# A change to a kernel

A Trainium2 kernel in raw Bass. Each change is traced through the code before it is run; then its result is given, and at the end why.

## The inputs

From the reference program:

~~~python
kernel_name = 'mk_conv_preact_d4_conv_nhwc128_r2_472845'
~~~

The reference program's inputs, by name, type and shape:

~~~text
x: float32 [1, 192, 192, 64]
L0_conv_mask: float32 [1, 192, 192]
L0_conv_ln1_w: float32 [64]
L0_conv_ln1_b: float32 [64]
L0_conv_Wl: float32 [64, 64]
L0_conv_Wr: float32 [64, 64]
L0_conv_Wlg: float32 [64, 64]
L0_conv_Wrg: float32 [64, 64]
L0_conv_Wog: float32 [64, 64]
L0_conv_ln2_w: float32 [64]
L0_conv_ln2_b: float32 [64]
L0_conv_Wout: float32 [64, 64]
L1_conv_mask: float32 [1, 192, 192]
L1_conv_ln_in_w: float32 [64]
L1_conv_ln_in_b: float32 [64]
L1_conv_w_a_p: float32 [64, 64]
L1_conv_b_a_p: float32 [64]
L1_conv_w_a_g: float32 [64, 64]
L1_conv_b_a_g: float32 [64]
L1_conv_w_b_p: float32 [64, 64]
L1_conv_b_b_p: float32 [64]
L1_conv_w_b_g: float32 [64, 64]
L1_conv_b_b_g: float32 [64]
L1_conv_w_g: float32 [64, 64]
L1_conv_b_g: float32 [64]
L1_conv_ln_out_w: float32 [64]
L1_conv_ln_out_b: float32 [64]
L1_conv_w_o: float32 [64, 64]
L1_conv_b_o: float32 [64]
L2_conv_norm_a: float32 [64]
L2_conv_norm_b: float32 [64]
L2_conv_Wl: float32 [64, 64]
L2_conv_bl: float32 [64]
L2_conv_Wr: float32 [64, 64]
L2_conv_br: float32 [64]
L2_conv_Wlg: float32 [64, 64]
L2_conv_blg: float32 [64]
L2_conv_Wrg: float32 [64, 64]
L2_conv_brg: float32 [64]
L2_conv_Wog: float32 [64, 64]
L2_conv_bog: float32 [64]
L2_conv_on_a: float32 [64]
L2_conv_on_b: float32 [64]
L2_conv_Wo: float32 [64, 64]
L2_conv_bo: float32 [64]
L3_conv_mask: bool [1, 192]
L3_conv_W_lr: float32 [64, 256]
L3_conv_W_gate: float32 [64, 64]
L3_conv_ln_w: float32 [64]
L3_conv_ln_b: float32 [64]
L3_conv_W_out: float32 [64, 64]
~~~

## The kernel

This version passes the check below. Parts that the changes do not touch are left out, as marked.

~~~python
from contextlib import ExitStack
import concourse.bass as bass
from concourse import mybir
F32 = mybir.dt.float32
BF16 = mybir.dt.bfloat16
U8 = mybir.dt.uint8
ALU = mybir.AluOpType
ACT = mybir.ActivationFunctionType
P = 128
C = 64
N = 192
HALF = N // 2
ROWS = 2
TILE = ROWS * N
TILES = HALF // ROWS
TAIL = N - P
COLS = 3 * C
RING = 4
TURNS = TILES // RING
PAIRS = RING // 2
PIECES = 6
EARLY = 8
SUBS = ROWS * TILES
GROUP = 4
GROUPS = C // GROUP
CHUNKS = TILE // P
LAYERS = 4
GN_EPS = 1e-5
LN_EPS = 1e-5
LN_W, LN_B, GATE_B, LN2_W, LN2_B, OUT_B, NCOL = 0, 1, 2, 3, 4, 5, 6
K_CENTRE, K_GROUP, K_IDENT, K_SEL, NCONST = 0, 128, 256, 384, 386
HAS_LN = (True, True, True, False)
IN_PARTS = (False, True, True, True)
HAS_MASK = (True, True, False, True)
GATE_FIRST = (True, False, True, False)
RES_SLOT = (None, 48, 32, 32)
T_SCALE = (1.0, 1.0, 1.0 / N, 1.0)
def build_triangle_layers(nc, x_in, params, consts, mask3_k, mask3_row, x_out):
    scratch = nc.dram_tensor("x_scratch", [TILES, P, TILE], F32).ap()
    gate_dram = nc.dram_tensor("gate_scratch", [TILES, P, TILE], F32).ap()
    t_f32 = nc.dram_tensor("t_scratch", [C, N * N], F32).ap()
    t_bf16 = nc.dram_tensor("t_scratch_bf16", [C, N * N], BF16).ap()
    with ExitStack() as ctx:
        def sb(name, shape, dt=F32):
            return ctx.enter_context(nc.sbuf_tensor(name, shape, dt))
        def sem(name):
            return ctx.enter_context(nc.semaphore(name))
        def sems(name, n=RING):
            return [sem(f"{name}{i}") for i in range(n)]
        lr = sb("lr", [P, COLS * N])
        in_ring = sb("in_ring", [P, RING, TILE])
        gate_ring = sb("gate_ring", [P, RING, TILE])
        new_ring = sb("new_ring", [P, RING, TILE])
        cen = sb("cen", [P, RING, TILE])
        sq = sb("sq", [P, 2, TILE])
# ... lines 56 to 78 left out
        w_centre = sb("w_centre", [P, P])
# ... lines 80 to 88 left out
        ps = ctx.enter_context(nc.psum_tensor("ps", [P, 8, 512], F32))
# ... lines 90 to 105 left out
        consts_loaded, params_loaded = sem("consts_loaded"), sem("params_loaded")
        turned_stored = sems("turned_stored", 2)
        consts_ready, shift_ready, bias_mm, params_chain, params_ready = (
            sem("consts_ready"), sem("shift_ready"), sem("bias_mm"), sem("params_chain"), sem("params_ready"))
        mask_ready = sem("mask_ready")
        stats_done, gn_dve, gn_pe, gn_pool = sem("stats_done"), sem("gn_dve"), sem("gn_pe"), sem("gn_pool")
        a_z, a_cen, a_sq, a_var, a_ve, a_rstd, a_rb, a_bc, a_xn = (
            sem("a_" + s) for s in ("z", "cen", "sq", "var", "ve", "rstd", "rb", "bc", "xn"))
        a_hi, a_lo, a_sq_lo = sem("a_hi"), sem("a_lo"), sem("a_sq_lo")
        a_gate_mm, a_gate, a_proj, a_sig, a_free = (
            sem("a_" + s) for s in ("gate_mm", "gate", "proj", "sig", "free"))
        b1_mm, b1_main, b1_tail = sem("b1_mm"), sem("b1_main"), sem("b1_tail")
        b2_z, b2_cen, b2_sq, b2_var, b2_std, b2_rstd, b2_rb, b2_bc, b2_zn = (
            sem("b2_" + s) for s in ("z", "cen", "sq", "var", "std", "rstd", "rb", "bc", "zn"))
        b2_aff, b2_val, b2_out, b2_gated, b2_new, b2_turned = (
            sem("b2_" + s) for s in ("aff", "val", "out", "gated", "new", "turned"))
        def x_src(l):
            return x_in if l == 0 else scratch
        def x_dst(l):
            return x_out if l == LAYERS - 1 else scratch
        def lr_view(l):
            flat = lr[:, :].bitcast(BF16)[:, 0:COLS * N] if l == 0 else lr[:, :]
            return flat.rearrange("p (a r e) -> p a e r", r=N, e=2)
        turned = lr[:, 0:N * HALF].rearrange("p (j i) -> p j i", i=HALF)
        x_all = lr[:, COLS * N // 2:].rearrange("p (t f) -> p t f", f=TILE)
        def t_dram(l):
            return t_bf16 if l == 0 else t_f32
        def t_tiles(l, n):
            return t_dram(l).rearrange("c (h t f) -> h c t f", h=2, f=TILE)[:, :, bass.ds(n, 2), :]
        def column_parts(l, tile):
            if l != 2:
                return [tile]
            return [tile.rearrange("p (r h i) -> p h r i", h=2, r=ROWS)[:, h, :, :] for h in range(2)]
        def x_parts(l, tile):
            if l != 2:
                return [tile]
            return [tile.rearrange("p (h r i) -> p h r i", h=2, r=ROWS)[:, h, :, :] for h in range(2)]
        slots = lr[:, :].rearrange("p (a f) -> p a f", f=TILE)
        def residual_slot(l, n):
            return x_all[:, n, :] if l == 0 else slots[:, RES_SLOT[l] + n, :]
        def freed_slots(l, g):
            main, tail = (2 * g - C // 4, C // 4) if l == 1 else (2 * g, C // 2)
            pairs = [main] if main >= 0 else []
            if g % 2:
                pairs += [tail + g - 1] + ([C // 2 + g - 1] if l == 1 else [])
            return [n for n in pairs if n < TILES]
        def two_tiles(dram, n):
            return dram.rearrange("t p f -> p t f")[:, bass.ds(n, 2), :]
        def t_slots(l, s, count=1):
            if l == 0:
                return in_ring[:, s:s + count, :].bitcast(BF16)[:, :, 0:TILE]
            return in_ring[:, s:s + count, :]
        def plane_out(l, g):
            main = in_ring[:, 2 * g:2 * g + 2, :].rearrange("p a b -> p (a b)")
            tail = cen[:, g, :]
            if l == 0:
                main, tail = main.bitcast(BF16)[:, 0:GROUP * N], tail.bitcast(BF16)[:, 0:2 * N]
            return main.rearrange("p (d q) -> p d q", q=N), tail.rearrange("p (d q) -> p d q", q=N)
        def in_count(l):
            return 16 * TURNS * (l - 1)
        n_params = [4 + HAS_LN[l] + (1 if l < 2 else (2 if HAS_MASK[l] else 0)) for l in range(LAYERS)]
        def params_count(l):
            return 16 * sum(n_params[:l + 1])
        def gated_before(l):
            return sum(TILES for m in range(l) if not GATE_FIRST[m])
        def val_before(l):
            return sum(TILES for m in range(l) if GATE_FIRST[m])
        def parts_before(l):
            return sum(TILES for m in range(l) if IN_PARTS[m])
        def slot_free(eng, semaphore, value):
            if not (isinstance(value, int) and value <= 0):
                eng.wait_ge(semaphore, value)
        def over_tiles(eng, step, reach=RING):
            last = TURNS - reach // RING
            for s in range(RING):
                step(s, 0, s, TILES - 1 - s)
            with eng.Fori(1, last) as i:
                for s in range(RING):
                    step(i * RING + s, i, s, reach)
            for n in range(last * RING, TILES):
                step(n, n // RING, n % RING, TILES - 1 - n)
        block = ctx.enter_context(nc.Block())
        @block.sync
        def _(sp):
            sp.dma_start(k[:, :], consts).then_inc(consts_loaded, 16)
            def load_params(l):
                pr = params[l]
                sp.dma_start(w_proj, pr["w_proj"]).then_inc(params_loaded, 16)
                if HAS_LN[l]:
                    sp.dma_start(proj_bias, pr["proj_bias"]).then_inc(params_loaded, 16)
                for tile, name in ((w_gate, "w_gate"), (w_out, "w_out")):
                    sp.dma_start(tile[:, :], pr[name]).then_inc(params_loaded, 16)
                sp.dma_start(cols[:, l % 2, :], pr["cols"]).then_inc(params_loaded, 16)
                if "mask" in pr:
# ... lines 200 to 204 left out
            for q in range(PIECES):
                tiles = slice(q * TILES // PIECES, (q + 1) * TILES // PIECES)
                sp.dma_start(x_all[:, tiles, :], x_in.rearrange("t p f -> p t f")[:, tiles, :]).then_inc(x_loaded[q], 16)
            def phase_a(l):
                src, used = x_src(l), (a_z if HAS_LN[l] else a_xn)
                lead = RING if HAS_LN[l] else 2
                def load(n, s):
                    sp.dma_start(in_ring[:, s, :], src[n, :, :]).then_inc(in_loaded[s], 16)
                def step(n, i, s, ahead):
                    if l and ahead >= RING + lead:
                        sp.wait_ge(used, l * TILES + n + lead + 1)
                        load(n + lead + RING, (s + lead) % RING)
                    sp.wait_ge(a_gate, l * TILES + n + 1)
                    sp.dma_start(gate_dram[n, :, :], gate_ring[:, s, :]).then_inc(gate_stored[s], 16)
                if l:
                    for n in range(RING):
                        load(n, n)
                    for n in range(lead):
                        sp.wait_ge(used, l * TILES + n + 1)
                        load(RING + n, n)
                over_tiles(sp, step, 2 * RING)
            def phase_b1(l):
                dram = t_dram(l).rearrange("(g d) (i j) -> g i d j", d=GROUP, j=N)
                for g in range(GROUPS):
                    main, tail = plane_out(l, g % 2)
                    sp.wait_ge(b1_main, l * GROUPS + g + 1)
                    sp.dma_start(dram[g, 0:P, :, :], main).then_inc(planes_stored[g % 2], 16)
                    sp.wait_ge(b1_tail, l * GROUPS + g + 1)
                    for e in range(2):
                        sp.dma_start(dram[g, P:N, e::2, :], tail[TAIL * e:TAIL * e + TAIL, :, :])\
                            .then_inc(planes_stored[g % 2], 16)
                    for n in freed_slots(l, g) if l else []:
                        sp.dma_start(slots[:, RES_SLOT[l] + n:RES_SLOT[l] + n + 2, :], two_tiles(x_src(l), n))\
                            .then_inc(res_loaded, 16)
            def phase_b2(l):
# ... lines 240 to 244 left out
                def load_t(n, s):
                    for h in range(2):
                        sp.dma_start(t_slots(l, s, 2)[C * h:C * h + C, :, :], t_tiles(l, n)[h, :, :, :])\
                            .then_inc(t_loaded[s // 2], 16)
                def load_gate(n, s):
                    sp.dma_start(gate_ring[:, s:s + 2, :], two_tiles(gate_dram, n)).then_inc(gate_loaded[s // 2], 16)
                def gate_used(n):
                    if GATE_FIRST[l]:
                        sp.wait_ge(b2_val, val_before(l) + n + 1)
                    else:
                        sp.wait_ge(b2_gated, gated_before(l) + n + 1)
# ... lines 256 to 258 left out
                for n in range(0, RING, 2):
                    sp.wait_ge(b2_z, l * TILES + n + 2)
                    load_t(RING + n, n)
                def step(n, i, s, ahead):
                    if s % 2 == 0:
                        return
                    if ahead >= 2 * RING:
                        sp.wait_ge(b2_z, l * TILES + n + RING + 1)
                        load_t(n - 1 + 2 * RING, s - 1)
                    if ahead >= RING:
                        gate_used(n)
                        load_gate(n - 1 + RING, s - 1)
                    if l != 1:
                        sp.wait_ge(b2_new, l * TILES + n + 1)
                        sp.dma_start(two_tiles(dst, n - 1), new_ring[:, s - 1:s + 1, :])\
                            .then_inc(new_stored[s // 2], 16)
                over_tiles(sp, step, 2 * RING)
                if l == 1:
                    sp.wait_ge(b2_turned, TILES)
                    quarters = scratch.rearrange("t (h2 c) (h f) -> h h2 c t f", h2=2, h=2)
                    for part, tiles in enumerate((slice(0, EARLY), slice(EARLY, TILES))):
                        for h in range(2):
                            for h2 in range(2):
                                rows = turned[C * h:C * h + C, h2 * HALF:(h2 + 1) * HALF, :]
                                sp.dma_start(quarters[h, h2, :, tiles, :],
                                             rows.rearrange("p (t r) i -> p t (r i)", r=ROWS)[:, tiles, :])\
                                    .then_inc(turned_stored[part], 16)
                    sp.wait_ge(turned_stored[0], 16 * 4)
                else:
                    stores = sum(1 for m in range(l + 1) if m != 1)
                    for s in range(PAIRS):
                        sp.wait_ge(new_stored[s], stores * 16 * TURNS)
            for l in range(LAYERS):
                phase_a(l)
                sp.wait_ge(a_free, (l + 1) * SUBS + 2)
                if l + 1 < LAYERS:
                    load_params(l + 1)
                phase_b1(l)
                phase_b2(l)
        @block.tensor
        def _(pe):
            def params_biases(l):
                pe.wait_ge(params_loaded, params_count(l))
                pe.wait_ge(shift_ready, l + 1)
                if HAS_LN[l]:
                    nc.tensor.matmul(ps[:, 7, 0:512], shift_w[:, :], w_proj, start=True, stop=True)
                nc.tensor.matmul(ps[:, 6, 400:401], w_gate[:, :], shift_col[:, :], start=True, stop=True)
                nc.tensor.matmul(ps[:, 6, 402:403], w_out[:, :], cols[:, l % 2, LN2_B:LN2_B + 1],
                                 start=True, stop=True).then_inc(bias_mm, 1)
            def group_norm(l):
                pe.wait_ge(gn_dve, 7 * l + 1)
                nc.tensor.matmul(ps[:, 6, 0:1], k_group, mv[:, 0:1], start=True, stop=True).then_inc(gn_pe, 1)
                pe.wait_ge(gn_dve, 7 * l + 4)
                nc.tensor.matmul(ps[:, 6, 2:3], k_group, gn_q, start=True, stop=True).then_inc(gn_pe, 1)
                pe.wait_ge(gn_dve, 7 * l + 6)
                nc.tensor.matmul(ps[:, 6, 4:5], k_centre, gn_b, start=True, stop=True).then_inc(gn_pe, 1)
            def phase_a(l):
                base = l * TILES
                ln = HAS_LN[l]
                pe.wait_ge(gn_dve, 7 * (l + 1))
                pe.wait_ge(params_ready, l + 1)
                passes = ((0, 0), (1, 0), (0, 1)) if IN_PARTS[l] else ((0, 0),)
                def moving(part, s):
                    return xn_parts[:, s % 2, part, :] if IN_PARTS[l] else val[:, s % 2, :]
                def half(h):
                    return slice(C * h, C * h + C)
                def gate_weights(part):
                    return w_gate_parts[:, part, :] if IN_PARTS[l] else w_gate[:, :]
                def proj_weights(part, h):
                    return w_parts[half(h), part, :] if IN_PARTS[l] else w_whole[half(h), :]
                def centre(n, i, s):
                    if l:
                        pe.wait_ge(in_loaded[s], in_count(l) + 16 * (i + 1))
                    slot_free(pe, a_sq, base + n - 1)
                    slot_free(pe, a_ve, base + n - 1)
                    for z, x in zip(column_parts(l, ps[:, s % 2, 0:TILE]),
                                    x_parts(l, in_ring[:, s, :]) if l else [x_all[:, n, :]]):
                        mm = nc.tensor.matmul(z, w_centre[:, :], x, start=True, stop=True)
                    mm.then_inc(a_z, 1)
                def variance(n, s):
                    pe.wait_ge(a_sq_lo, base + n + 1)
                    for j in range(CHUNKS):
                        for part in (sq_high, sq_low):
                            mm = nc.tensor.matmul(ps[:, s % 2, TILE + 2 * j:TILE + 2 * j + 2],
                                                  part[:, s % 2, P * j:P * j + P], sel_bf[:, :],
                                                  start=part is sq_high, stop=part is sq_low)
                    mm.then_inc(a_var, 1)
                def spread(n, s):
                    pe.wait_ge(a_rb, base + n + 1)
                    slot_free(pe, a_xn, base + n)
                    for j in range(CHUNKS):
                        mm = nc.tensor.transpose(ps[:, 2, P * j:P * j + P], rb[:, s % 2, P * j:P * j + P], k_ident)
                    mm.then_inc(a_bc, 1)
                def gate(n, s):
                    if IN_PARTS[l]:
# ... lines 354 to 357 left out
                    for w, x in passes:
                        mm = nc.tensor.matmul(ps[:, 3, 0:TILE], gate_weights(w), moving(x, s),
                                              start=(w, x) == passes[0], stop=(w, x) == passes[-1])
                    mm.then_inc(a_gate_mm, 1)
                def project(n, s, r):
                    m = ROWS * n + r
                    if r == 0 or not ln:
                        pe.wait_ge(a_free, l * SUBS + m + 1)
                    banks = [ps[:, 4 + 2 * r + h, 0:2 * COLS].rearrange("p (v c) -> p v c", v=2) for h in range(2)]
# ... lines 367 to 389 left out
                    else:
                        narrow()
                        mm = wide()
                    mm.then_inc(a_proj, 1)
                def step(n, i, s, ahead):
                    gate(n, s)
                    if ln and ahead >= 1:
                        spread(n + 1, (s + 1) % RING)
                    project(n, s, 0)
                    project(n, s, 1)
                    if ln and ahead >= 4:
                        centre(n + 4, i + 1, s)
                    if ln and ahead >= 3:
                        variance(n + 3, (s + 3) % RING)
# ... lines 404 to 413 left out
            def keep_clock(bank, count):
                for _ in range(count):
                    nc.tensor.matmul(ps[:, bank, 0:TILE], k_centre, k[:, 0:TILE], start=True, stop=True)
            def phase_b1(l):
                v = lr_view(l)
                pe.wait_ge(a_free, (l + 1) * SUBS + 2)
                def main_lr(d):
                    return v[:, d // 2, d % 2, :], v[:, (C + d) // 2, d % 2, :]
                def tail_lr(d):
                    rows, e = slice(TAIL * (d % 2), TAIL * (d % 2) + TAIL), d // 2 % 2
                    return v[rows, (2 * C + d // 2) // 2, e, :], v[rows, (2 * C + C // 2 + d // 2) // 2, e, :]
                def wide(part, g, b, first, last):
                    for i in range(GROUP):
                        left, right = part(GROUP * g + i)
                        mm = nc.tensor.matmul(ps[:, b + i % 2, N * (i // 2):N * (i // 2) + N], left[:, 0:P], right,
                                              start=first and i < 2, stop=last and i >= 2, skip_group_check=True)
                    return mm
                def narrow(part, g, b, first, last):
                    for i in range(GROUP):
                        left, right = part(GROUP * g + i)
                        half = slice(TAIL * (i % 2), TAIL * (i % 2) + TAIL)
                        mm = nc.tensor.matmul(ps[half, b + 2, N * (i // 2):N * (i // 2) + N], left[:, P:N], right,
                                              start=first and i < 2, stop=last and i >= 2, skip_group_check=True)
                    return mm
                for g in range(GROUPS):
                    if g == GROUPS // 2 and l + 1 < LAYERS:
                        params_biases(l + 1)
                    b = 3 * (g % 2)
                    if g >= 2:
                        pe.wait_ge(b1_main, l * GROUPS + g - 1)
                        pe.wait_ge(b1_tail, l * GROUPS + g - 1)
                    if g % 2 == 0:
                        wide(main_lr, g, b, True, False)
                        narrow(main_lr, g, b, True, False)
                        narrow(tail_lr, g, b, False, True)
                        mm = wide(tail_lr, g, b, False, True)
                    else:
                        wide(tail_lr, g, b, True, False)
                        narrow(tail_lr, g, b, True, False)
                        narrow(main_lr, g, b, False, True)
                        mm = wide(main_lr, g, b, False, True)
                    mm.then_inc(b1_mm, 1)
            def phase_b2(l):
                base = l * TILES
                w_c = centre_bf[:, :] if l == 0 else k_centre
                def centre(n, i, s):
                    pe.wait_ge(t_loaded[s // 2], 32 * (l * TURNS + i + 1))
                    slot_free(pe, b2_sq, base + n - 1)
                    nc.tensor.matmul(ps[:, s % 2, 0:TILE], w_c, t_slots(l, s)[:, 0, :],
                                     start=True, stop=True).then_inc(b2_z, 1)
                def variance(n, s):
                    pe.wait_ge(b2_sq, base + n + 1)
                    slot_free(pe, b2_std, base + n - 1)
                    for j in range(CHUNKS):
                        mm = nc.tensor.matmul(ps[:, 6 + s % 2, 2 * j:2 * j + 2],
                                              sq[:, s % 2, P * j:P * j + P], k_sel, start=True, stop=True)
                    mm.then_inc(b2_var, 1)
                def spread(n, s):
                    pe.wait_ge(b2_rb, base + n + 1)
                    slot_free(pe, b2_zn, base + n - 1)
                    for j in range(CHUNKS):
                        mm = nc.tensor.transpose(ps[:, 2 + s % 2, P * j:P * j + P], rb[:, s % 2, P * j:P * j + P],
                                                 k_ident)
                    mm.then_inc(b2_bc, 1)
                def out(n, s):
                    if GATE_FIRST[l]:
# ... lines 480 to 491 left out
                lead = 0 if GATE_FIRST[l] else 1
                def step(n, i, s, ahead):
                    if ahead >= 3:
                        variance(n + 3, (s + 3) % RING)
                    if ahead >= 5:
                        centre(n + 5, i + (s + 5) // RING, (s + 5) % RING)
                    if ahead >= 2:
                        spread(n + 2, (s + 2) % RING)
                    if ahead >= lead:
                        out(n + lead, (s + lead) % RING)
# ... lines 502 to 529 left out
        def _(act):
            def phase_a(l):
                base = l * TILES
                ln = HAS_LN[l]
                act.wait_ge(gn_dve, 7 * (l + 1))
                act.wait_ge(params_ready, l + 1)
                def centred(n, s):
                    act.wait_ge(a_z, base + n + 1)
                    slot_free(act, a_xn, base + n - RING + 1)
                    slot_free(act, a_var, base + n - 1)
                    nc.scalar.activation(cen[:, s, :], ps[:, s % 2, 0:TILE], ACT.Identity, bias=gn_cb)\
                        .then_inc(a_cen, 1)
                    nc.scalar.activation(sq[:, s % 2, :], ps[:, s % 2, 0:TILE], ACT.Square, bias=gn_cb)\
                        .then_inc(a_sq, 1)
                def plain(n, i, s):
                    act.wait_ge(in_loaded[s], in_count(l) + 16 * (i + 1))
                    slot_free(act, a_lo, parts_before(l) + n - 1)
                    nc.scalar.activation(xn[:, s % 2, :], in_ring[:, s, :], ACT.Identity, bias=gn_b, scale=gn_a)\
                        .then_inc(a_xn, 1)
                def gate(n, i, s):
                    act.wait_ge(a_gate_mm, base + n + 1)
                    slot_free(act, gate_stored[s], 16 * (l * TURNS + i))
                    nc.scalar.activation(gate_ring[:, s, :], ps[:, 3, 0:TILE], ACT.Sigmoid, bias=gate_bias[:, 0:1])\
                        .then_inc(a_gate, 1)
                def sigmoids(n, s, r):
                    m = ROWS * n + r
                    act.wait_ge(a_proj, l * SUBS + m + 1)
                    act.wait_ge(a_free, l * SUBS + m + 1)
                    nc.scalar.activation(act_out[:, r, :].rearrange("p (h c) -> p h c", h=2),
                                         ps[:, 4 + 2 * r:6 + 2 * r, COLS:2 * COLS], ACT.Sigmoid).then_inc(a_sig, 1)
                def high(n, s):
                    act.wait_ge(a_xn, base + n + 1)
                    slot_free(act, a_proj, l * SUBS + ROWS * (n - 1))
                    out = xn_parts[:, s % 2, 0, :] if IN_PARTS[l] else val[:, s % 2, :]
                    nc.scalar.activation(out, xn[:, s % 2, :], ACT.Copy, bias=1.0 if ln else 0.0).then_inc(a_hi, 1)
                def step(n, i, s, ahead):
                    gate(n, i, s)
                    if not ln and ahead >= 1:
                        high(n + 1, (s + 1) % RING)
                    if not ln and ahead >= 2:
                        plain(n + 2, i + (s + 2) // RING, (s + 2) % RING)
                    if ln and ahead >= 1:
                        high(n + 1, (s + 1) % RING)
                    sigmoids(n, s, 0)
                    sigmoids(n, s, 1)
                    if ln and ahead >= 4:
                        centred(n + 4, s)
                if ln:
                    centred(0, 0)
                    centred(1, 1)
                    centred(2, 2)
                    centred(3, 3)
                    high(0, 0)
                else:
                    plain(0, 0, 0)
                    high(0, 0)
                    plain(1, 0, 1)
                over_tiles(act, step)
            def phase_b1(l):
                for g in range(GROUPS):
                    main, _ = plane_out(l, g % 2)
                    act.wait_ge(b1_mm, l * GROUPS + g + 1)
                    if g >= 2:
                        act.wait_ge(planes_stored[g % 2], 48 * (l * (GROUPS // 2) + g // 2))
                    b = 3 * (g % 2)
                    nc.scalar.activation(main.rearrange("p (a e) q -> p e a q", e=2),
                                         ps[:, b:b + 2, 0:2 * N].rearrange("p e (a q) -> p e a q", q=N),
                                         ACT.Copy).then_inc(b1_main, 1)
            def phase_b2(l):
                base = l * TILES
                def centred(n, s):
                    act.wait_ge(b2_z, base + n + 1)
                    slot_free(act, b2_zn, base + n - RING + 1)
                    slot_free(act, b2_var, base + n - 1)
                    nc.scalar.activation(cen[:, s, :], ps[:, s % 2, 0:TILE], ACT.Copy, scale=T_SCALE[l])\
                        .then_inc(b2_cen, 1)
                    nc.scalar.activation(sq[:, s % 2, :], ps[:, s % 2, 0:TILE], ACT.Square, scale=T_SCALE[l])\
                        .then_inc(b2_sq, 1)
                def deviation(n, s):
                    act.wait_ge(b2_var, base + n + 1)
                    slot_free(act, b2_rstd, base + n - 1)
                    nc.scalar.activation(ve[:, s % 2, :], ps[:, 6 + s % 2, 0:2 * CHUNKS], ACT.Sqrt,
                                         bias=eps_col[:, :]).then_inc(b2_std, 1)
                def spread(n, s):
                    act.wait_ge(b2_rstd, base + n + 1)
                    slot_free(act, b2_bc, base + n - 1)
                    nc.scalar.activation(rb[:, s % 2, :].rearrange("p (a c) -> p a c", c=C),
                                         rstd[:, s % 2, :].rearrange("p (a o) -> p a o", o=1)
                                         .broadcast_to([P, 2 * CHUNKS, C]), ACT.Copy).then_inc(b2_rb, 1)
                def affine(n, s):
                    act.wait_ge(b2_zn, base + n + 1)
                    slot_free(act, b2_val, val_before(l) + n - 1)
                    nc.scalar.activation(act_out[:, s % 2, :], xn[:, s % 2, :], ACT.Identity,
                                         bias=cols[:, l % 2, LN2_B:LN2_B + 1],
                                         scale=cols[:, l % 2, LN2_W:LN2_W + 1]).then_inc(b2_aff, 1)
                def turn(n, s):
                    act.wait_ge(b2_new, base + n + 1)
                    nc.scalar.activation(turned[:, :, bass.ds(ROWS * n, ROWS)].rearrange("p j i -> p i j"),
                                         new_ring[:, s, :].rearrange("p (r j) -> p r j", r=ROWS),
                                         ACT.Copy).then_inc(b2_turned, 1)
                def step(n, i, s, ahead):
                    if ahead >= 2:
                        spread(n + 2, (s + 2) % RING)
                    if GATE_FIRST[l] and ahead >= 1:
                        affine(n + 1, (s + 1) % RING)
                    if ahead >= 3:
                        deviation(n + 3, (s + 3) % RING)
                    if l == 1 and not (isinstance(n, int) and n == 0):
                        turn(n - 1, (s - 1) % RING)
                    if ahead >= 5:
                        centred(n + 5, (s + 5) % RING)
                nc.scalar.activation(root_table[:, :], eps_col[:, :], ACT.Sqrt)
                centred(0, 0)
                centred(1, 1)
                deviation(0, 0)
                centred(2, 2)
                deviation(1, 1)
                spread(0, 0)
                centred(3, 3)
                spread(1, 1)
                deviation(2, 2)
                centred(4, 0)
                if GATE_FIRST[l]:
                    affine(0, 0)
                over_tiles(act, step, 2 * RING)
                if l == 1:
                    turn(TILES - 1, RING - 1)
            for l in range(LAYERS):
                phase_a(l)
                phase_b1(l)
                phase_b2(l)
        @block.vector
        def _(dve):
            dve.sem_inc(a_free, 2)
            dve.wait_ge(consts_loaded, 16)
            nc.vector.memset(averager[:, :], 1 / P)
            nc.vector.memset(eps_col[:, :], LN_EPS)
            nc.vector.tensor_copy(sel_bf[:, :], k_sel)
            nc.vector.tensor_copy(centre_bf[:, :], k_centre).then_inc(consts_ready, 1)
            chain = [0]
            def link(ins):
                chain[0] += 1
                ins.then_inc(params_chain, 1)
                dve.wait_ge(params_chain, chain[0])
            def params_shift(l):
# ... lines 675 to 678 left out
                if HAS_LN[l]:
                    link(nc.vector.tensor_tensor(shift_col[:, :], c[:, LN_B:LN_B + 1], c[:, LN_W:LN_W + 1], ALU.subtract))
                    nc.vector.tensor_scalar(shift_w[:, :], averager[:, :], shift_col[:, :], None, ALU.mult)\
                        .then_inc(shift_ready, 1)
                else:
                    nc.vector.memset(shift_col[:, :], 0.0).then_inc(shift_ready, 1)
            def params_scaled(l):
# ... lines 686 to 707 left out
                else:
                    nc.vector.tensor_tensor(out_bias[:, l % 2:l % 2 + 1], ps[:, 6, 402:403], c[:, OUT_B:OUT_B + 1], ALU.add)
                    nc.vector.tensor_scalar(w_out_s[:, l % 2, :], w_out[:, :], c[:, LN2_W:LN2_W + 1], None,
                                            ALU.mult).then_inc(params_ready, 1)
            def group_norm(l):
# ... lines 713 to 719 left out
                dve.wait_ge(gn_dve, b + 3)
                nc.vector.scalar_tensor_tensor(gn_q, gn_dev, gn_dev, mv[:, 1:2], ALU.mult, ALU.add).then_inc(gn_dve, 1)
                dve.wait_ge(gn_pe, 3 * l + 2)
                nc.vector.tensor_scalar(gn_ve, ps[:, 6, 2:3], GN_EPS, None, ALU.add).then_inc(gn_dve, 1)
                dve.wait_ge(gn_pool, l + 1)
                nc.vector.tensor_scalar(gn_b, gn_mean, gn_a, -1.0, ALU.mult, ALU.mult).then_inc(gn_dve, 1)
                nc.vector.tensor_scalar(w_centre[:, :], k_centre, gn_a, None, ALU.mult)
                dve.wait_ge(gn_pe, 3 * l + 3)
                nc.vector.tensor_copy(gn_cb, ps[:, 6, 4:5]).then_inc(gn_dve, 1)
            def phase_a(l):
                base = l * TILES
                ln = HAS_LN[l]
                out5 = lr_view(l).rearrange("p a e (h r) -> p h a e r", h=2)
                mask4 = mask[:, :, :].rearrange("p t (h r) -> p t h r", h=2)
                if l:
                    dve.wait_ge(b1_mm, l * GROUPS)
                if l == 2:
                    for part in range(2):
                        dve.wait_ge(turned_stored[part], 16 * 4)
                def square_low(n, s):
                    dve.wait_ge(a_sq, base + n + 1)
                    nc.vector.tensor_tensor(sq_low[:, s % 2, :], sq[:, s % 2, :], sq_high[:, s % 2, :], ALU.subtract).then_inc(a_sq_lo, 1)
                def var_eps(n, s):
                    dve.wait_ge(a_var, base + n + 1)
                    slot_free(dve, a_rstd, base + n - 1)
                    nc.vector.tensor_scalar(ve[:, s % 2, :], ps[:, s % 2, TILE:TILE + 2 * CHUNKS], LN_EPS, None,
                                            ALU.add).then_inc(a_ve, 1)
                def normalise(n, s):
                    dve.wait_ge(a_bc, base + n + 1)
                    dve.wait_ge(a_cen, base + n + 1)
                    if IN_PARTS[l]:
                        slot_free(dve, a_lo, parts_before(l) + n - 1)
                    else:
                        slot_free(dve, a_hi, base + n - 1)
                    nc.vector.tensor_tensor(xn[:, s % 2, :], ps[:, 2, 0:TILE], cen[:, s, :], ALU.mult)\
                        .then_inc(a_xn, 1)
                def low(n, s):
                    dve.wait_ge(a_hi, base + n + 1)
                    nc.vector.scalar_tensor_tensor(xn_parts[:, s % 2, 1, :], xn[:, s % 2, :], 1.0 if ln else 0.0,
                                                   xn_parts[:, s % 2, 0, :], ALU.add, ALU.subtract).then_inc(a_lo, 1)
                def glu(n, r):
                    m = ROWS * n + r
                    dve.wait_ge(a_sig, l * SUBS + m + 1)
                    sig = act_out[:, r, :].rearrange("p (h c) -> p h c", h=2)
                    if HAS_MASK[l]:
                        for h in range(2):
                            for t, (lo, hi) in enumerate(((0, P), (P, COLS))):
                                ins = nc.vector.scalar_tensor_tensor(
# ... lines 768 to 770 left out
                                    sig[:, h, lo:hi].rearrange("p (a e) -> p a e", e=2), ALU.mult, ALU.mult)
                        ins.then_inc(a_free, 1)
                    else:
                        nc.vector.tensor_tensor(
                            out5[:, :, :, :, m],
                            ps[:, 4 + 2 * r:6 + 2 * r, 0:COLS].rearrange("p h (a e) -> p h a e", e=2),
                            sig.rearrange("p h (a e) -> p h a e", e=2), ALU.mult).then_inc(a_free, 1)
                def step(n, i, s, ahead):
                    if not (isinstance(n, int) and n == 0):
                        glu(n - 1, 1)
                    if ln and ahead >= 2:
                        var_eps(n + 2, (s + 2) % RING)
                    if ln and ahead >= 1:
                        normalise(n + 1, (s + 1) % RING)
                    if ln and ahead >= 3:
                        square_low(n + 3, (s + 3) % RING)
                    if IN_PARTS[l] and ahead >= 1:
                        low(n + 1, (s + 1) % RING)
                    glu(n, 0)
# ... lines 790 to 800 left out
            def phase_b1(l):
                for g in range(GROUPS):
                    if g == GROUPS // 4 and l + 1 < LAYERS:
                        params_shift(l + 1)
                    if g == GROUPS // 2 + 1 and l + 1 < LAYERS:
                        params_scaled(l + 1)
                    _, tail = plane_out(l, g % 2)
                    dve.wait_ge(b1_mm, l * GROUPS + g + 1)
                    if g >= 2:
                        dve.wait_ge(planes_stored[g % 2], 48 * (l * (GROUPS // 2) + g // 2))
                    nc.vector.tensor_copy(tail, ps[:, 3 * (g % 2) + 2, 0:2 * N].rearrange("p (a q) -> p a q", q=N))\
                        .then_inc(b1_tail, 1)
            def phase_b2(l):
                base = l * TILES
                def inverse(n, s):
                    dve.wait_ge(b2_std, base + n + 1)
                    slot_free(dve, b2_rb, base + n - 1)
                    nc.vector.reciprocal(rstd[:, s % 2, :], ve[:, s % 2, :]).then_inc(b2_rstd, 1)
                def normalise(n, s):
                    dve.wait_ge(b2_bc, base + n + 1)
                    dve.wait_ge(b2_cen, base + n + 1)
                    if GATE_FIRST[l]:
                        slot_free(dve, b2_aff, val_before(l) + n - 1)
                    else:
                        slot_free(dve, b2_out, base + n - 1)
                    nc.vector.tensor_tensor(xn[:, s % 2, :], ps[:, 2 + s % 2, 0:TILE], cen[:, s, :], ALU.mult)\
                        .then_inc(b2_zn, 1)
                def finish(n, i, s):
                    bias = out_bias[:, l % 2:l % 2 + 1]
                    dve.wait_ge(b2_out, base + n + 1)
                    if GATE_FIRST[l]:
                        res = x_parts(l, residual_slot(l, n))
                        slot_free(dve, new_stored[s // 2], 16 * (l // 2 * TURNS + i))
                        for new, out, x in zip(column_parts(l, new_ring[:, s, :]),
                                                 column_parts(l, ps[:, 4 + s % 2, 0:TILE]), res):
                            ins = nc.vector.scalar_tensor_tensor(new, out, bias, x, ALU.add, ALU.add)
                        ins.then_inc(b2_new, 1)
                    else:
                        dve.wait_ge(gate_loaded[s // 2], 16 * (l * TURNS + i + 1))
                        slot_free(dve, b2_new, base + n - 1)
                        nc.vector.scalar_tensor_tensor(val[:, s % 2, :], ps[:, 4 + s % 2, 0:TILE], bias,
                                                       gate_ring[:, s, :], ALU.add, ALU.mult).then_inc(b2_gated, 1)
                def statistics(n, s):
                    dve.wait_ge(b2_new, base + n + 1)
                    nc.vector.bn_stats(stats[:, n, :], new_ring[:, s, :]).then_inc(stats_done, 1)
                lead = 0 if GATE_FIRST[l] else 1
                def step(n, i, s, ahead):
                    if ahead >= 3:
                        inverse(n + 3, (s + 3) % RING)
                    if ahead >= 2:
                        normalise(n + 2, (s + 2) % RING)
                    if not (isinstance(n, int) and n == 0) and l + 1 < LAYERS:
                        statistics(n - 1, (s - 1) % RING)
                    if ahead >= lead:
                        finish(n + lead, i + (s + lead) // RING, (s + lead) % RING)
# ... lines 856 to 869 left out
            for q in range(PIECES):
                dve.wait_ge(x_loaded[q], 16)
                with dve.Fori(q * TURNS // PIECES, (q + 1) * TURNS // PIECES) as i:
                    for s in range(RING):
                        n = i * RING + s
                        nc.vector.bn_stats(stats[:, n, :], x_all[:, n, :]).then_inc(stats_done, 1)
            group_norm(0)
            for l in range(LAYERS):
# ... lines 878 to 883 left out
        def _(pool):
# ... lines 885 to 888 left out
            def group_norm(l):
                pool.wait_ge(gn_dve, 7 * l + 5)
                nc.gpsimd.tensor_tensor(gn_a, gn_ve, half_col[:, 0:1], ALU.pow).then_inc(gn_pool, 1)
            def phase_a(l):
                base = l * TILES
                ln = HAS_LN[l]
                def inverse(n, s):
                    pool.wait_ge(a_ve, base + n + 1)
                    slot_free(pool, a_rb, base + n - 1)
                    nc.gpsimd.tensor_tensor(rstd[:, s % 2, :], ve[:, s % 2, :], half_col[:, :], ALU.pow)\
                        .then_inc(a_rstd, 1)
                def spread(n, s):
                    pool.wait_ge(a_rstd, base + n + 1)
                    slot_free(pool, a_bc, base + n - 1)
                    nc.gpsimd.tensor_tensor(rb[:, s % 2, :].rearrange("p (a c) -> p a c", c=C),
                                            rstd[:, s % 2, :].rearrange("p (a o) -> p a o", o=1)
                                            .broadcast_to([P, 2 * CHUNKS, C]),
                                            one_col[:, :].rearrange("p (a o) -> p a o", o=1)
                                            .broadcast_to([P, 2 * CHUNKS, C]), ALU.mult).then_inc(a_rb, 1)
                def step(n, i, s, ahead):
                    if ahead >= 2:
                        inverse(n + 2, (s + 2) % RING)
                        spread(n + 2, (s + 2) % RING)
                if ln:
                    inverse(0, 0)
                    spread(0, 0)
                    inverse(1, 1)
                    spread(1, 1)
                    over_tiles(pool, step)
            def phase_b2(l):
# ... lines 919 to 925 left out
                def residual(n, i, s):
# ... lines 927 to 932 left out
                    nc.gpsimd.tensor_tensor(new_ring[:, s, :], val[:, s % 2, :], residual_slot(l, n), ALU.add)\
                        .then_inc(b2_new, 1)
                def step(n, i, s, ahead):
                    if not GATE_FIRST[l]:
                        residual(n, i, s)
                    elif ahead >= 1:
                        gated(n + 1, i + (s + 1) // RING, (s + 1) % RING)
# ... lines 940 to 953 left out
    part = np.arange(P)
# ... lines 955 to 961 left out
def kernel(**inputs):
# ... lines 963 to 966 left out
    def to_tiles(x):
        return np.ascontiguousarray(x.reshape(2, TILES, ROWS, N, C).transpose(1, 0, 4, 2, 3)).reshape(TILES, P, TILE)
    def blocks(w):
        out = np.zeros((P, P), np.float32)
        out[:C, :C] = w
        out[C:, C:] = w
        return out
    def params(l, left, right, left_g, right_g, gate, out, bias, ln, ln2, gate_b, out_b):
        values, gates = np.concatenate([left, right], 1), np.concatenate([left_g, right_g], 1)
        tails = [[np.concatenate([a[..., e::2], b[..., e::2]], -1) for a, b in ((left, right), (left_g, right_g))]
# ... lines 977 to 985 left out
    def mask_tiles(m):
        mt = m.reshape(N, N).T
        return np.stack([mt[:P], np.concatenate([mt[P:], mt[P:]], 0)], 1)
# ... lines 989 to 1009 left out
    def dram_in(name, array):
        arrays[name] = np.ascontiguousarray(array)
        return nc.dram_tensor(name, array.shape, mybir.dt.from_np(array.dtype), kind="ExternalInput").ap()
# ... lines 1013 to 1017 left out
    out_ap = nc.dram_tensor("out", (TILES, P, TILE), F32, kind="ExternalOutput").ap()
# ... lines 1019 to 1023 left out
~~~

## The check

Each version is built for the chip and then run in the instruction-level simulator with its race detector on. The run must end, and the outputs must be finite and agree with the reference within bounds. A version can fail by a data race, a semaphore race, a deadlock, NaN or inf, wrong values, a read of memory that it has not written, or a refusal by the build. The simulator fills memory that was never written with NaN and refuses most reads of bytes that still belong to an earlier tile.

## Change 1, to the kernel above

~~~diff
--- before.py
+++ after.py
@@ -20,6 +20,7 @@
 PAIRS = RING // 2
 PIECES = 6
 EARLY = 8
+SHARE = 12
 SUBS = ROWS * TILES
 GROUP = 4
 GROUPS = C // GROUP
@@ -33,6 +34,7 @@
 IN_PARTS = (False, True, True, True)
 HAS_MASK = (True, True, False, True)
 GATE_FIRST = (True, False, True, False)
+TURN_CUTS = (0, 24, 40, TILES)
 RES_SLOT = (None, 48, 32, 32)
 T_SCALE = (1.0, 1.0, 1.0 / N, 1.0)
 def build_triangle_layers(nc, x_in, params, consts, mask3_k, mask3_row, x_out):
@@ -126,20 +128,14 @@
         def lr_view(l):
             flat = lr[:, :].bitcast(BF16)[:, 0:COLS * N] if l == 0 else lr[:, :]
             return flat.rearrange("p (a r e) -> p a e r", r=N, e=2)
-        turned = lr[:, 0:N * HALF].rearrange("p (j i) -> p j i", i=HALF)
+        def turned(q):
+            first, behind = ROWS * TURN_CUTS[q], ROWS * TURN_CUTS[q + 1]
+            return lr[:, N * first:N * behind].rearrange("p (j i) -> p j i", i=behind - first)
         x_all = lr[:, COLS * N // 2:].rearrange("p (t f) -> p t f", f=TILE)
         def t_dram(l):
             return t_bf16 if l == 0 else t_f32
         def t_tiles(l, n):
             return t_dram(l).rearrange("c (h t f) -> h c t f", h=2, f=TILE)[:, :, bass.ds(n, 2), :]
-        def column_parts(l, tile):
-            if l != 2:
-                return [tile]
-            return [tile.rearrange("p (r h i) -> p h r i", h=2, r=ROWS)[:, h, :, :] for h in range(2)]
-        def x_parts(l, tile):
-            if l != 2:
-                return [tile]
-            return [tile.rearrange("p (h r i) -> p h r i", h=2, r=ROWS)[:, h, :, :] for h in range(2)]
         slots = lr[:, :].rearrange("p (a f) -> p a f", f=TILE)
         def residual_slot(l, n):
             return x_all[:, n, :] if l == 0 else slots[:, RES_SLOT[l] + n, :]
@@ -175,13 +171,19 @@
         def slot_free(eng, semaphore, value):
             if not (isinstance(value, int) and value <= 0):
                 eng.wait_ge(semaphore, value)
-        def over_tiles(eng, step, reach=RING):
+        def over_tiles(eng, step, reach=RING, cut=None, later=None):
             last = TURNS - reach // RING
             for s in range(RING):
                 step(s, 0, s, TILES - 1 - s)
-            with eng.Fori(1, last) as i:
+            if cut:
+                with eng.Fori(1, cut) as i:
+                    for s in range(RING):
+                        step(i * RING + s, i, s, reach)
+                for n in range(cut * RING, (cut + 1) * RING):
+                    step(n, cut, n % RING, TILES - 1 - n)
+            with eng.Fori(cut + 1 if cut else 1, last) as i:
                 for s in range(RING):
-                    step(i * RING + s, i, s, reach)
+                    (later or step)(i * RING + s, i, s, reach)
             for n in range(last * RING, TILES):
                 step(n, n // RING, n % RING, TILES - 1 - n)
         block = ctx.enter_context(nc.Block())
@@ -272,18 +274,34 @@
                         sp.wait_ge(b2_new, l * TILES + n + 1)
                         sp.dma_start(two_tiles(dst, n - 1), new_ring[:, s - 1:s + 1, :])\
                             .then_inc(new_stored[s // 2], 16)
-                over_tiles(sp, step, 2 * RING)
+                rows_out = scratch.rearrange("t (h2 c) (r h i) -> h h2 r c t i", h2=2, r=ROWS, h=2)
+                def store_turned(q, tiles, part):
+                    for h in range(2):
+                        for h2 in range(2):
+                            rows = turned(q)[C * h:C * h + C, h2 * HALF:(h2 + 1) * HALF, :]
+                            for r in range(ROWS):
+                                sp.dma_start(rows_out[h, h2, r, :, tiles, ROWS * TURN_CUTS[q]:ROWS * TURN_CUTS[q + 1]],
+                                             rows.rearrange("p (t r) i -> p r t i", r=ROWS)[:, r, tiles, :])\
+                                    .then_inc(turned_stored[part], 16)
+                def step_and_store(n, i, s, ahead):
+                    step(n, i, s, ahead)
+                    if isinstance(n, int) and s == RING - 1 and n >= TURN_CUTS[1]:
+                        q, share = (0, i - TURN_CUTS[1] // RING) if n < TURN_CUTS[2] else (1, 2 * (i - TURN_CUTS[2] // RING))
+                        sp.wait_ge(b2_turned, TURN_CUTS[q + 1])
+                        for k in range(share, share + 1 + q):
+                            store_turned(q, slice(SHARE * k, SHARE * k + SHARE), 0)
                 if l == 1:
+                    for n in range(RING):
+                        step(n, 0, n, TILES - 1 - n)
+                    with sp.Fori(1, TURN_CUTS[1] // RING) as i:
+                        for s in range(RING):
+                            step(i * RING + s, i, s, 2 * RING)
+                    for n in range(TURN_CUTS[1], TILES):
+                        step_and_store(n, n // RING, n % RING, TILES - 1 - n)
                     sp.wait_ge(b2_turned, TILES)
-                    quarters = scratch.rearrange("t (h2 c) (h f) -> h h2 c t f", h2=2, h=2)
                     for part, tiles in enumerate((slice(0, EARLY), slice(EARLY, TILES))):
-                        for h in range(2):
-                            for h2 in range(2):
-                                rows = turned[C * h:C * h + C, h2 * HALF:(h2 + 1) * HALF, :]
-                                sp.dma_start(quarters[h, h2, :, tiles, :],
-                                             rows.rearrange("p (t r) i -> p t (r i)", r=ROWS)[:, tiles, :])\
-                                    .then_inc(turned_stored[part], 16)
-                    sp.wait_ge(turned_stored[0], 16 * 4)
+                        store_turned(2, tiles, part)
+                    sp.wait_ge(turned_stored[0], 16 * 8 * (2 * TILES // SHARE + 1))
                 else:
                     stores = sum(1 for m in range(l + 1) if m != 1)
                     for s in range(PAIRS):
@@ -331,10 +349,8 @@
                         pe.wait_ge(in_loaded[s], in_count(l) + 16 * (i + 1))
                     slot_free(pe, a_sq, base + n - 1)
                     slot_free(pe, a_ve, base + n - 1)
-                    for z, x in zip(column_parts(l, ps[:, s % 2, 0:TILE]),
-                                    x_parts(l, in_ring[:, s, :]) if l else [x_all[:, n, :]]):
-                        mm = nc.tensor.matmul(z, w_centre[:, :], x, start=True, stop=True)
-                    mm.then_inc(a_z, 1)
+                    nc.tensor.matmul(ps[:, s % 2, 0:TILE], w_centre[:, :], in_ring[:, s, :] if l else x_all[:, n, :],
+                                     start=True, stop=True).then_inc(a_z, 1)
                 def variance(n, s):
                     pe.wait_ge(a_sq_lo, base + n + 1)
                     for j in range(CHUNKS):
@@ -622,12 +638,14 @@
                     nc.scalar.activation(act_out[:, s % 2, :], xn[:, s % 2, :], ACT.Identity,
                                          bias=cols[:, l % 2, LN2_B:LN2_B + 1],
                                          scale=cols[:, l % 2, LN2_W:LN2_W + 1]).then_inc(b2_aff, 1)
-                def turn(n, s):
+                def turn(n, s, q):
                     act.wait_ge(b2_new, base + n + 1)
-                    nc.scalar.activation(turned[:, :, bass.ds(ROWS * n, ROWS)].rearrange("p j i -> p i j"),
+                    nc.scalar.activation(turned(q)[:, :, bass.ds(ROWS * n - ROWS * TURN_CUTS[q], ROWS)].rearrange("p j i -> p i j"),
                                          new_ring[:, s, :].rearrange("p (r j) -> p r j", r=ROWS),
                                          ACT.Copy).then_inc(b2_turned, 1)
-                def step(n, i, s, ahead):
+                def chunk(n):
+                    return sum(n >= cut for cut in TURN_CUTS[1:-1])
+                def step(n, i, s, ahead, q=0):
                     if ahead >= 2:
                         spread(n + 2, (s + 2) % RING)
                     if GATE_FIRST[l] and ahead >= 1:
@@ -635,7 +653,7 @@
                     if ahead >= 3:
                         deviation(n + 3, (s + 3) % RING)
                     if l == 1 and not (isinstance(n, int) and n == 0):
-                        turn(n - 1, (s - 1) % RING)
+                        turn(n - 1, (s - 1) % RING, chunk(n - 1) if isinstance(n, int) else q)
                     if ahead >= 5:
                         centred(n + 5, (s + 5) % RING)
                 nc.scalar.activation(root_table[:, :], eps_col[:, :], ACT.Sqrt)
@@ -651,9 +669,12 @@
                 centred(4, 0)
                 if GATE_FIRST[l]:
                     affine(0, 0)
-                over_tiles(act, step, 2 * RING)
                 if l == 1:
-                    turn(TILES - 1, RING - 1)
+                    over_tiles(act, step, 2 * RING, TURN_CUTS[1] // RING,
+                               lambda n, i, s, ahead: step(n, i, s, ahead, 1))
+                    turn(TILES - 1, RING - 1, 2)
+                else:
+                    over_tiles(act, step, 2 * RING)
             for l in range(LAYERS):
                 phase_a(l)
                 phase_b1(l)
@@ -734,8 +755,8 @@
                 if l:
                     dve.wait_ge(b1_mm, l * GROUPS)
                 if l == 2:
-                    for part in range(2):
-                        dve.wait_ge(turned_stored[part], 16 * 4)
+                    dve.wait_ge(turned_stored[0], 16 * 8 * (2 * TILES // SHARE + 1))
+                    dve.wait_ge(turned_stored[1], 16 * 8)
                 def square_low(n, s):
                     dve.wait_ge(a_sq, base + n + 1)
                     nc.vector.tensor_tensor(sq_low[:, s % 2, :], sq[:, s % 2, :], sq_high[:, s % 2, :], ALU.subtract).then_inc(a_sq_lo, 1)
@@ -829,12 +850,9 @@
                     bias = out_bias[:, l % 2:l % 2 + 1]
                     dve.wait_ge(b2_out, base + n + 1)
                     if GATE_FIRST[l]:
-                        res = x_parts(l, residual_slot(l, n))
                         slot_free(dve, new_stored[s // 2], 16 * (l // 2 * TURNS + i))
-                        for new, out, x in zip(column_parts(l, new_ring[:, s, :]),
-                                                 column_parts(l, ps[:, 4 + s % 2, 0:TILE]), res):
-                            ins = nc.vector.scalar_tensor_tensor(new, out, bias, x, ALU.add, ALU.add)
-                        ins.then_inc(b2_new, 1)
+                        nc.vector.scalar_tensor_tensor(new_ring[:, s, :], ps[:, 4 + s % 2, 0:TILE], bias, residual_slot(l, n),
+                                                       ALU.add, ALU.add).then_inc(b2_new, 1)
                     else:
                         dve.wait_ge(gate_loaded[s // 2], 16 * (l * TURNS + i + 1))
                         slot_free(dve, b2_new, base + n - 1)
~~~

### Trace

1. Hunks in order.
- `SHARE = 12` and `TURN_CUTS = (0, 24, 40, 48)` are new constants.
- `turned` becomes `turned(q)`, three views of `lr`; `column_parts` and `x_parts` are deleted.
- `over_tiles` gains `cut` and `later`.
- Sync `phase_b2`: the line `over_tiles(sp, step, 2 * RING)` is removed. `rows_out`, `store_turned` and `step_and_store` are added, and under `if l == 1` a hand-written loop over `step`. It touches `scratch`, `turned_stored`, `b2_turned`, and through `step` also `t_loaded`, `gate_loaded`, `new_stored`.
- Tensor `centre` of `phase_a`: one matmul into `ps[:, s % 2, 0:TILE]`, increments `a_z`.
- Scalar `turn` takes `q`; `chunk` is new; `step` passes a chunk index.
- Scalar loop: layer 1 uses `cut` = 6 and a `later` lambda; other layers keep the old call.
- Vector `phase_a` at `l == 2`: new counts on `turned_stored`.
- Vector `finish`: one `scalar_tensor_tensor` on the whole tile, increments `b2_new`.

2. Constants: HALF = 96, TILE = 384, TILES = 48, TURNS = 12, PAIRS = 2, SUBS = 96. `turned(0)` is `lr[:, 0:9216]` with i = 48, `turned(1)` is `lr[:, 9216:15360]` with i = 32, `turned(2)` is `lr[:, 15360:18432]` with i = 16. Together they cover the old `0:N * HALF` = 0:18432. Layer 1 residuals start at slot 48, element 48 × 384 = 18432, so the ranges meet without overlap.

3. `over_tiles` with `cut=None`: the `if cut` block is skipped, the loop is `Fori(1, last)` and `(later or step)` is `step`, which reproduces the old sequence. With `cut` = 6, reach 8, `last` = 10: tiles 0–3 static, `Fori(1, 6)` tiles 4–23, static 24–27, `Fori(7, 10)` tiles 28–39 with `q` = 1, static 40–47. Every tile appears once.

4. Does `turn` stay inside its chunk? In the first loop `turn(n - 1)` covers tiles 3–22 with `q` = 0, offsets 6–44, below 48. Static n = 24 turns tile 23, `chunk(23)` = 0, offset 46. n = 25 turns tile 24, chunk 1, offset 0. The second loop turns tiles 27–38, offsets 6–28. n = 40 turns tile 39, chunk 1, offset 30 of 32. n = 41 turns tile 40, chunk 2, offset 0. The final `turn(47, 3, 2)` has offset 94 − 80 = 14 of 16. All 48 writes are in range and `b2_turned` ends at 48.

5. Sync layer 1 stores. `step_and_store` fires at n = 27, 31, 35, 39 with `q` = 0 and `share` = 0, 1, 2, 3, one `store_turned` each, tiles 0–47 in slices of 12, after `sp.wait_ge(b2_turned, 24)`. At n = 43 and 47, `q` = 1, `share` = 0 and 2, `range(share, share + 2)`, after `b2_turned >= 40`. That is 8 calls of 8 DMAs on `turned_stored[0]`, plus one for chunk 2: 9 × 8 × 16 = 1152, equal to `16 * 8 * (2 * 48 // 12 + 1)`. `turned_stored[1]` gets 128 = `16 * 8`. Both waits ask for the full totals, so partial completions cannot meet them. The early stores overwrite `scratch`, which layer 1's residual loads read; the waits on `res_loaded` are left out.

6. Layout for layer 2: `rows_out` splits a tile's free axis as `(r h i)`, the order that `column_parts` used for the result, so the single matmul and the single `scalar_tensor_tensor` see matching columns. The matmul writes 384 fp32 columns in one bank; the Vector instruction has one PSUM tensor input. `a_z` and `b2_new` still rise by one per tile. Both are legal and keep their counts.

7. What goes with the removed `over_tiles(sp, step, 2 * RING)`? It stood before `if l == 1:` and ran for all four layers. After the change `step` is called only inside `if l == 1:`. The `else:` branch holds only
`stores = sum(1 for m in range(l + 1) if m != 1)` and `sp.wait_ge(new_stored[s], stores * 16 * TURNS)`.
For l = 0, 2, 3 these lines of `step` vanish: `load_t(n - 1 + 2 * RING, s - 1)`, `load_gate(n - 1 + RING, s - 1)`, the waits on `b2_z`, `gate_used`, `b2_new`, and the store `.then_inc(new_stored[s // 2], 16)`. Lines 240–244 and 256–258 are left out; they lie before the definition of `step`, so they cannot call it.

8. Layer 0, sync queue. The printed prologue waits `b2_z >= 2` and `>= 4` and loads tiles 4–5 and 6–7. Then come only definitions, then `sp.wait_ge(new_stored[0], 1 * 16 * 12)` = 192. In the passing code `step` stores at odd s, one DMA per pair per turn, 12 × 16 = 192, so that store accounts for the whole count. With it gone `new_stored[0]` stays at 0, and the sync queue, the one that would issue the store, stops there.

9. Layer 0, tensor engine. `centre` waits `t_loaded[s // 2] >= 32 * (i + 1)`. Each `load_t` adds 32. In the passing code the first load of turn 2 is `step` at n = 1: `load_t(8, 0)`, taking `t_loaded[0]` from 64 to 96. `step` at n = 3 calls `centre(8, 0 + 8 // 4, 0)`, so i = 2 and the wait is for 96. No load brings it there; `t_loaded[0]` stays at 64 and the tensor engine stops in step 3, before `spread(5)` and `out(3)`.

10. The other engines in layer 0. Scalar `centred(8)` waits `b2_z >= 9`; `b2_z` ends at 8. Vector `finish(3)` waits `b2_out >= 4`, which follows the blocked `centre(8)`. Had it gone further, `finish(4)` would wait `new_stored[0] >= 16`, also never met. The GpSimd `gated` is left out; it depends on these same producers.

11. Is anything met earlier? Layer 0 `phase_a` is unchanged in effect: for l = 0 the old loop issued the same single matmul on `x_all[:, n, :]`. `phase_b1` is untouched. Tiles 0–7 of `phase_b2` run with their old loads and waits. At build time the new stores are three-dimensional patterns, `c t i`, with contiguous runs of 48, 32 or 16 fp32 and at most 64 × 40 runs per DMA over 16 engines, far under the 65,535 descriptors per engine given by the Trainium skill, "DMA: Bandwidth & Descriptors". The name `k` in `step_and_store` is local to that function, so the tile `k` elsewhere keeps its meaning.

12. Weighing. The stall of steps 8 and 9 occurs on every schedule, in layer 0, on semaphores whose producers are no longer emitted. The layer 1 code, including the early overwrite of `scratch` left open in step 5, is never reached. The new operands checked in steps 6 and 11 are legal. The forecast is a build that succeeds and a run that hangs in layer 0 `phase_b2`, on `new_stored[0] >= 192` and `t_loaded[0] >= 96`.

Verdict before the run: it deadlocks (chance of passing: 2 in 100).

### Result

The version deadlocked.

~~~text
DeadlockException: Deadlock detected!
simulate(): machine quiescent with 5 timeline(s) still parked — deadlock:
  The program has branches, so an instruction said to be still to come may never run.
  Core 0: SP is stuck at I-236 (EventSemaphore, just before kernel.py:214): new_stored0 (Sem118) is 0 and must be >= 192. Nothing found on this core adds to it.
  Core 0: ACT is stuck at I-6588 (EventSemaphore, just before kernel.py:620): b2_z (Sem157) is 8 and must be >= 9. PE I-2080 (Matmult, kernel.py:478) would add 1, but comes 1 instruction after I-2079, where PE is stuck; 55 more instructions would add to it.
  Core 0: PL is stuck at I-12522 (EventSemaphore, just before kernel.py:942): gate_loaded0 (Sem116) is 16 and must be >= 32. SP I-486 (DMACopy, kernel.py:252) would add 16, but comes 135 instructions after I-236, where SP is stuck; 9 more instructions would add to it.
  Core 0: DVE is stuck at I-9846 (EventSemaphore, just before kernel.py:847): b2_bc (Sem164) is 5 and must be >= 6. PE I-2085 (Matmult, kernel.py:491) would add 1, but comes 5 instructions after I-2079, where PE is stuck; 58 more instructions would add to it.
  Core 0: PE is stuck at I-2079 (EventSemaphore, just before kernel.py:478): t_loaded0 (Sem114) is 64 and must be >= 96. SP I-484 (DMACopy, kernel.py:249) would add 16, but comes 133 instructions after I-236, where SP is stuck; 23 more instructions would add to it.
~~~

## Trying a fix

Steps 7 to 9 found it: SP's `new_stored0` at 0 of 192 and PE's `t_loaded0` at 64 of 96 are those stalls. ACT, PL and DVE wait downstream. The `else:` branch must call the ordinary loop again; layer 1 already has its own.

~~~diff
--- before.py
+++ after.py
@@ -304,4 +304,5 @@
                     sp.wait_ge(turned_stored[0], 16 * 8 * (2 * TILES // SHARE + 1))
                 else:
+                    over_tiles(sp, step, 2 * RING)
                     stores = sum(1 for m in range(l + 1) if m != 1)
                     for s in range(PAIRS):
~~~

Layers 0, 2 and 3 regain twelve stores per pair, so `new_stored[0]` reaches 192 in layer 0, and `t_loaded[0]` passes 96. Layer 1 then runs for the first time: its totals of 1152 and 128 balance, and its `b2_turned` waits come after the loads they need. The remaining risk is its early stores into `scratch`, whose order after the residual loads likely rests on a left-out `res_loaded` wait. A pass is expected. Chance of passing: 84 in 100.

The patched version passed the check.

The run confirms that with the loop back in the `else:` branch all four layers end with right values; the patched version was not run on a chip. The patch cures the fault, adds no order to layer 1 and gives up no part of the change. The forecast's likely `res_loaded` wait was a guess at left-out lines. The pass does not show that wait, and no hunk was tested alone.

## Why change 1 failed

The rule comes from the code: a wait passes only if increments that reach its value are issued by instructions that are not themselves held behind that wait. Before the change the unconditional `over_tiles(sp, step, 2 * RING)` protected these lines, since it ran ahead of the `new_stored` wait in layers 0, 2 and 3. A chip would hang too (not run): the Trainium skill, "Debugging Trainium Hangs", names unsatisfiable semaphore waits as a cause of hangs.

The trace in hindsight. Step 7 decided it; steps 8 and 9 hold against the message.

Step 10 places Vector's stop wrongly in "Vector `finish(3)` waits `b2_out >= 4`": that wait is in the code, but Vector stops before it in the loop's step 3, in `normalise(5)`, on `b2_bc >= 6`.

Step 11 is false in "Tiles 0–7 of `phase_b2` run with their old loads": the gate loads for tiles 4–7 went with `step`, so `gate_loaded0` stays 16.

Step 10's remark on `gated` rested on left-out lines; the message settles it as the wait for 32 on `gate_loaded0`. Step 12's "producers are no longer emitted" is exact for `new_stored0`; for `t_loaded0` the message lists later loads, the first of them on SP behind its stuck wait. Step 5's early overwrite of `scratch` also rested on left-out waits. The patched version keeps it and the simulator accepts it; on a chip it is not run.

To carry over. When a loop call shared by all layers is replaced by a special version for one layer, check that every other layer still issues that loop's work. Then match each wait, on every engine, to increments that are still issued and are not held behind a wait that cannot pass.
